# A change to a kernel

A Trainium2 kernel in raw Bass. Each change is traced through the code before it is run; then its result is given, and at the end why.

## The inputs

From the reference program:

~~~python
kernel_name = 'mk_decoder_postln_d1_seqx_r4_e0d5b6'
~~~

The reference program's inputs, by name, type and shape:

~~~text
x: float32 [2, 1024, 256]
ctx_1024: float32 [2, 77, 256]
mask_BxSxS2_ik1: int32 [2, 1024, 77]
L0_attn_Wq: float32 [256, 256]
L0_attn_Wk: float32 [256, 256]
L0_attn_Wv: float32 [256, 256]
L0_xattn_Wq: float32 [256, 256]
L0_xattn_bq: float32 [256]
L0_xattn_Wk: float32 [256, 256]
L0_xattn_bk: float32 [256]
L0_xattn_Wv: float32 [256, 256]
L0_xattn_bv: float32 [256]
L0_xattn_Wo: float32 [256, 256]
L0_xattn_bo: float32 [256]
L0_ffn_Wg: float32 [256, 8]
L0_ffn_bg: float32 [8]
L0_ffn_W1: float32 [8, 256, 512]
L0_ffn_b1: float32 [8, 512]
L0_ffn_W2: float32 [8, 512, 256]
L0_ffn_b2: float32 [8, 256]
L0_ffn_gamma: float32 [256]
L0_ffn_beta: float32 [256]
~~~

## The kernel

This version passes the check below. Parts that the changes do not touch are left out, as marked.

~~~python
from contextlib import ExitStack
import concourse.bass as bass
from concourse import mybir
ALU = mybir.AluOpType
ACT = mybir.ActivationFunctionType
AX_X = mybir.AxisListType.X
F32 = mybir.dt.float32
BF16 = mybir.dt.bfloat16
I32 = mybir.dt.int32
U32 = mybir.dt.uint32
P = 128
B, S, D = 2, 1024, 256
H, HD = 16, 16
SC = 77
NE, F = 8, 512
NT = B * S // P
C2 = D // P
TG = B * S // 512
GH = 4
NG = H // GH
NGRP = B * NG
KT = S // P
UNITS = 2 * NGRP
STEPS = KT * GH
VW = 32
PR = 8
# ... lines 27 to 32 stand in the diff
Q_BLOCKS = ((0, 0, 3), (48, 0, 2), (80, 0, 1))
K_BLOCKS = ((0, 0, 1), (16, 0, 1), (32, 0, 1), (48, 1, 1), (64, 1, 1), (80, 2, 1))
EC = 17
MASK_STEPS = 9
GATE_STEPS = 12
LATE = 17
LOADS = len(Q_BLOCKS) + len(K_BLOCKS)
FC = F // P
def build(nc, t):
    with ExitStack() as ctx:
        def sb(name, shape, dt=F32):
            return ctx.enter_context(nc.sbuf_tensor(name, shape, dt))
        def sem(name):
            return ctx.enter_context(nc.semaphore(name))
        bank = [ctx.enter_context(nc.psum_tensor(f"bank{i}", [P, 512], F32)) for i in range(4, 8)]
        quad = ctx.enter_context(nc.psum_tensor("quad", [P, 4, 512], F32))
        bank = [quad[:, i, :] for i in range(4)] + [b[:, :] for b in bank]
        scratch = {w: nc.dram_tensor(f"{w}_parts", (2 * B, 3, HD, 2 * GH * S), BF16, kind="Internal").ap()
                   for w in "qk"}
        ident = sb("ident", [P, P])
# ... lines 53 to 55 left out
        w_in = {n: sb(n, [P, C2, D]) for n in ("wq", "wk", "wv", "cwq", "cwk", "cwv", "cwo")}
        xres = sb("xres", [P, NT, D])
        attn = sb("attn", [P, 4, 4, 4, GH * HD])
        acc = attn[:, :, :, :, :].rearrange("p a k q c -> p (a k q c)").rearrange("p (n d) -> p n d", d=D)
        stats = sb("stats", [P, NT, 6])
        lnv = sb("lnv", [P, 8, NT])
# ... lines 62 to 71 stand in the diff
        bg = sb("bg", [P, NE])
        b1 = sb("b1", [P, NE, FC])
        one = sb("one", [P, 1])
        b1e = sb("b1e", [P, 2, FC])
        b2 = sb("b2", [NE, D])
        credit = sb("credit", [P, 8])
        first = ctx.enter_context(ExitStack())
        def sb1(name, shape, dt=F32):
            return first.enter_context(nc.sbuf_tensor(name, shape, dt))
# ... lines 81 to 85 left out
        v_all = sb1("v_all", [P, NGRP, KT, GH, VW])
        vslot = [sb1(f"vslot{i}", [P, KT, GH, VW]) for i in range(2)]
        probs = sb1("probs", [P, PR, 512])
        rowmax = sb1("rowmax", [P, 2, 16])
        negparts = sb1("negparts", [P, 2, 32], BF16)
        negrows = sb1("negrows", [32, 2, P], BF16)
# ... lines 92 to 107 stand in the diff
        x2l = sb("x2l", [P, C2, B * S], BF16)
        logits = sb("logits", [P, 4, NE])
        top = sb("top", [P, 4, 8])
        topi = sb("topi", [P, 4, 8], U32)
        topf = sb("topf", [P, 4, 8])
        gw = sb("gw", [P, 4, 4])
# ... lines 114 to 121 stand in the diff
        hh = sb("hh", [P, 2, FC, 512], BF16)
        hl = sb("hl", [P, 2, FC, 512], BF16)
        loaded = {n: sem(n) for n in ("w_loaded", "const_loaded", "x_loaded")}
        xT_loaded = [sem(f"xT_loaded{i}") for i in range(TG)]
        qk_ready, hi_done, rest_done, mid_done, parts_done = map(sem, ("qk_ready", "hi_done", "rest_done", "mid_done", "parts_done"))
        parts_stored = [sem(f"parts_stored{i}") for i in range(3)]
        v_ready, v_done, v_zeroed = sem("v_ready"), sem("v_done"), sem("v_zeroed")
        ones_set = sem("ones_set")
        stack_loaded = [sem(f"stack_loaded{i}") for i in range(2)]
        vslot_loaded = [sem(f"vslot_loaded{i}") for i in range(2)]
        max_ready, max_taken = sem("max_ready"), sem("max_taken")
        neg_hi, neg_parts, neg_turned, neg_rows = map(sem, ("neg_hi", "neg_parts", "neg_turned", "neg_rows"))
        neg_loaded = sem("neg_loaded")
        scores_ready, probs_ready, probs_used = map(sem, ("scores_ready", "probs_ready", "probs_used"))
        o_copied, o_turned, o_recip, o_normed = map(sem, ("o_copied", "o_turned", "o_recip", "o_normed"))
        out_stored = sem("out_stored")
        mask_loaded, mask_step, kbd_done = sem("mask_loaded"), sem("mask_step"), sem("kbd_done")
# ... lines 139 to 148 stand in the diff
        gates_done, gates_turned, gT_done, bias_ready, acc_set = map(sem, ("gates_done", "gates_turned", "gT_done", "bias_ready", "acc_set"))
        w_fetched = [sem("w1_fetched"), sem("w2_fetched")]
        out_done = sem("out_done")
        w_split = sem("w_split")
        h_ready, hid_done, hh_done, hl_done = map(sem, ("h_ready", "hid_done", "hh_done", "hl_done"))
        e_ready, e_added = sem("e_ready"), sem("e_added")
        block = ctx.enter_context(nc.Block())
        QK_JOBS, V_JOBS = 4 * TG, 2 * TG
        QK_BANK = [4 + n % 2 for n in range(QK_JOBS)]
        V_BANK = [6 + m % 2 for m in range(V_JOBS)]
# ... lines 159 to 161 left out
        def _(sp):
# ... lines 163 to 184 left out
            def store_parts(n):
# ... lines 186 to 188 left out
                for part in range(3):
                    layout = {"q": "d (h j s) -> h j d s", "k": "d (j h s) -> h j d s"}[w]
                    dst = scratch[w][b * 2 + half, part, :, :].rearrange(layout, h=2, s=512)[g % 2]
                    sp.dma_start(dst, parts[:, n % 3, part, :]).then_inc(parts_stored[n % 3], 16)
            def load_group(pair, slot):
                for row, part, n in Q_BLOCKS:
                    src = scratch["q"][bass.ds(pair, 1), part:part + n, :, :].rearrange("o r d (h g s) -> g (o r d) h s", h=2, g=2)[slot]
                    sp.dma_start(qstack[slot][row:row + n * HD, :, :, :].rearrange("p h j s -> p h (j s)"), src).then_inc(stack_loaded[slot], 16)
                for row, part, n in K_BLOCKS:
                    src = scratch["k"][bass.ds(pair, 1), part:part + n, :, :].rearrange("o r d (g s) -> g (o r d) s", g=2)[slot]
# ... lines 199 to 201 left out
            def load_negmax(rows_done, k1):
                slot, half = unit_slot(k1), k1 % 2
# ... lines 204 to 209 left out
            for i in range(3):
                sp.wait_ge(parts_stored[i], 48 * len(range(i, 8, 3)))
            sp.wait_ge(v_done, 4)
            load_group(0, 0)
            load_group(0, 1)
            for n in range(8, QK_JOBS):
                store_parts(n)
            load_negmax(1, 0)
# ... lines 218 to 223 stand in the diff
                    load_negmax(u + 2, k + 1)
                if k % 2 == 1 and not last:
                    sp.wait_ge(probs_used, u * STEPS + (STEPS + PR))
                    load_group(it + 1, unit_slot(k))
            with sp.Fori(0, 3) as it:
# ... lines 229 to 246 left out
        def _(pe):
# ... lines 248 to 342 left out
            def unit(it, k, last):
# ... lines 344 to 385 left out
                else:
                    pe.wait_ge(o_normed, u + 1)
                for qt in range(4):
                    tr = pe.transpose(bank[7][:, qt * P:qt * P + P], outT[:, qt * P:qt * P + P], ident[:, :])
                tr.then_inc(o_turned, 1)
            with pe.Fori(0, 3) as it:
                for k in range(4):
# ... lines 393 to 465 stand in the diff
                    for i in range(4):
                        tr = pe.transpose(bank[4 + c][:, i * P:i * P + P], x2[:, i, c * P:c * P + P], ident[:, :])
                    tr.then_inc(x2_turned, 1)
                pe.wait_ge(x2T_done, g * 2 + 2)
                for i in range(4):
                    for c in range(C2):
                        mm = pe.matmul(bank[6][:, i * NE:(i + 1) * NE], x2T[:, c, i * P:i * P + P], wg[:, c, :], start=(c == 0), stop=(c == C2 - 1))
                mm.then_inc(logits_ready, 1)
                pe.wait_ge(gates_done, g + 1)
                for i in range(4):
                    tr = pe.transpose(bank[7][0:NE, i * P:i * P + P], pick[:, 0, i, :], ident[:, :])
                tr.then_inc(gates_turned, 1)
                pe.wait_ge(gT_done, g + 1)
                for i in range(4):
                    mm = pe.matmul(bank[i // 2][:, (i % 2) * D:(i % 2 + 1) * D], gT[:, i, :], b2[:, :], start=True, stop=True)
# ... lines 481 to 483 left out
            def hidden(e, eo, g):
# ... lines 485 to 488 left out
                for fc in range(FC):
                    pe.wait_ge(hid_done, n * FC + fc + 1)
                    terms = [(w, x, c) for c in range(C2) for w, x in ((wh, x2h), (wh, x2l), (wl, x2h))]
                    for k, (w, x, c) in enumerate(terms):
                        mm = pe.matmul(bank[fc], w[:, c, fc * P:fc * P + P], x[:, c, tok], start=(k == 0), stop=(k == len(terms) - 1))
                    mm.then_inc(h_ready, 1)
            def output(e, eo, g):
# ... lines 496 to 498 left out
                for i in range(4):
                    pe.wait_ge(e_added, n * 4 + i + 1)
                    terms = [(a, w, fc) for fc in range(FC) for a, w in ((hh, wh), (hl, wh), (hh, wl))]
                    for k, (a, w, fc) in enumerate(terms):
                        mm = pe.matmul(bank[4 + i][:, 0:D], a[:, g % 2, fc, i * P:i * P + P], w[:, fc, :], start=(k == 0), stop=(k == len(terms) - 1))
# ... lines 504 to 516 left out
        def _(dve):
            def split(n):
                hi, mid, low = (parts[:, n % 3, i, :] for i in range(3))
                dve.wait_ge(hi_done, n + 1)
                dve.tensor_tensor(rest[:, n % 2, :], bank[QK_BANK[n]], hi, ALU.subtract).then_inc(rest_done, 1)
                dve.wait_ge(rest_done, n + 1)
                dve.tensor_copy(mid, rest[:, n % 2, :]).then_inc(mid_done, 1)
                dve.wait_ge(mid_done, n + 1)
                dve.tensor_tensor(low, rest[:, n % 2, :], mid, ALU.subtract).then_inc(parts_done, 1)
# ... lines 526 to 535 stand in the diff
                                  AX_X, ALU.max).then_inc(max_taken, 1)
            def negate(u, k):
                m, hi, low = rowmax[:, k % 2, :], negparts[:, k % 2, 0:16], negparts[:, k % 2, 16:32]
                dve.wait_ge(max_taken, u * 16 + 18)
                dve.tensor_scalar(hi, m, -1.0, None, ALU.mult).then_inc(neg_hi, 1)
                dve.wait_ge(neg_hi, u + 1)
                dve.scalar_tensor_tensor(low, m, -1.0, hi, ALU.mult, ALU.subtract).then_inc(neg_parts, 1)
# ... lines 543 to 545 left out
            for i in range(7):
                for u, p in (early[i * 3:i * 3 + 3] if i < 6 else early[18:]):
                    if (u, p) == (1, 0):
                        negate(0, 0)
# ... lines 550 to 555 stand in the diff
                    for p in range(AHEAD, 16):
                        reduce_max(u + 1, k + 1, p)
                    negate(u + 1, k + 1)
# ... lines 559 to 564 stand in the diff
                dve.wait_ge(o_recip, u + 1)
                inv = rden[:, :].rearrange("p (q j o) -> p q j o", q=4, o=1).to_broadcast([P, 4, GH, HD])
                dst = attn[:, bass.ds(it, 1), k, :, :].rearrange("p o q (j d) -> p (o q) j d", d=HD)
                dve.tensor_tensor(dst, sums[:, :, :, 0:HD], inv, ALU.mult).then_inc(o_normed, 1)
            with dve.Fori(0, 3) as it:
                for k in range(4):
# ... lines 571 to 670 stand in the diff
                    norm_tile(x2[:, i, :], g * 4 + i).then_inc(x2_done, 1)
                for c in range(C2):
                    dve.wait_ge(x2h_done, g * 2 + c + 1)
                    dve.tensor_tensor(x2l[:, c, bass.ds(g * 512, 512)], bank[4 + c], x2h[:, c, bass.ds(g * 512, 512)],
                                      ALU.subtract).then_inc(x2l_done, 1)
                steps = [0]
                def step(ins):
                    ins.then_inc(gate_step, 1)
                    steps[0] += 1
                    dve.wait_ge(gate_step, g * GATE_STEPS + steps[0])
# ... lines 681 to 733 left out
            def expert_pair(e, last):
                for k in range(2 * TG):
                    if k < 2 * TG - 1:
                        split_hidden(e, (k + 1) // TG, (k + 1) % TG)
                    elif not last:
                        split_hidden(e + 1, 0, 0)
                    add_expert(e, k // TG, k % TG)
            split_hidden(0, 0, 0)
            with dve.Fori(0, NE // 2 - 1) as e:
                expert_pair(e, False)
            expert_pair(NE // 2 - 1, True)
            dve.wait_ge(e_added, 4 * NE * TG + 4)
# ... lines 746 to 759 stand in the diff
        @block.scalar
        def _(act):
            def high(n):
# ... lines 763 to 765 left out
                act.activation(parts[:, n % 3, 0, :], bank[QK_BANK[n]], ACT.Copy).then_inc(hi_done, 1)
# ... lines 767 to 786 left out
            def exps(u, k, i):
# ... lines 788 to 790 left out
                act.activation(probs[:, i % PR, :], bank[4 + i % 2], ACT.Exp, scale=INV4).then_inc(probs_ready, 1)
            def unit(it, k):
# ... lines 793 to 796 left out
                act.wait_ge(o_turned, u + 1)
                act.activation(outT[:, :], bank[6], ACT.Copy).then_inc(o_copied, 1)
# ... lines 799 to 842 stand in the diff
                    act.activation(x2T[:, c, :], bank[4 + c], ACT.Copy).then_inc(x2T_done, 1)
                    act.activation(x2h[:, c, bass.ds(g * 512, 512)], bank[4 + c], ACT.Copy).then_inc(x2h_done, 1)
                act.wait_ge(gap_done, g + 1)
                act.activation(gw[:, :, 1], gw[:, :, 0], ACT.Exp).then_inc(gap_exp, 1)
            def relu(e, eo, g):
                n = (e * 2 + eo) * TG + g
                for fc in range(FC):
                    m = n * FC + fc
# ... lines 851 to 854 left out
                    act.activation(hid[:, fc, :], bank[fc], ACT.Relu, bias=b1e[:, eo, fc:fc + 1]).then_inc(hid_done, 1)
            with act.Fori(0, NE // 2) as e:
# ... lines 857 to 864 stand in the diff
            pool.wait_ge(v_zeroed, 1)
            pool.memset(v_all[:, :, :, :, HD + 1:VW], 0.0).then_inc(v_zeroed, 1)
# ... lines 867 to 870 left out
            pool.memset(credit[:, 0:1], 0.0).then_inc(max_taken, 2)
            pool.wait_ge(max_taken, 2)
            pool.memset(credit[:, 1:2], 0.0).then_inc(probs_ready, 2)
            pool.wait_ge(probs_ready, 2)
            pool.memset(credit[:, 2:3], 0.0).then_inc(probs_used, PR)
# ... lines 876 to 883 stand in the diff
                pool.wait_ge(s_, k_)
                pool.memset(credit[:, 4:5], 0.0).then_inc(ones_set, 1)
            count = [0]
            def step(ins):
                ins.then_inc(mask_step, 1)
# ... lines 889 to 899 stand in the diff
                    step(pool.tensor_tensor(kbd[:, b, half, :, :],
# ... lines 901 to 923 stand in the diff
                for k, (raw, w) in enumerate(((w1raw, w1), (w2raw, w2))):
                    pool.wait_ge(w_fetched[k], m * 16 + 16)
                    pool.tensor_tensor(w[eo][0][:, :, :], raw[:, :, :], one[:, :].rearrange("p (a b) -> p a b", a=1).to_broadcast(list(raw.shape)), ALU.mult).then_inc(w_split, 1)
                    if k == 0:
                        pool.tensor_copy(b1e[:, eo, :].rearrange("p (o c) -> p o c", o=1), b1[:, bass.ds(m, 1), :]).then_inc(w_split, 1)
                    pool.wait_ge(w_split, m * 5 + (2, 4)[k])
                    pool.tensor_tensor(w[eo][1][:, :, :], raw[:, :, :], w[eo][0][:, :, :], ALU.subtract).then_inc(w_split, 1)
# ... lines 931 to 936 stand in the diff
    from concourse.bass_utils import run_bass_kernel_spmd as run
    x = np.ascontiguousarray(inputs["x"]).reshape(B * S, D)
    def a(name):
        return np.ascontiguousarray(inputs[name])
    arrays = {
        "ctxT": np.ascontiguousarray(a("ctx_1024").reshape(B * SC, D).T), "mask": a("mask_BxSxS2_ik1").reshape(B * S, SC),
        "cwq": a("L0_xattn_Wq"), "cwk": a("L0_xattn_Wk"), "cwv": a("L0_xattn_Wv"), "cwo": a("L0_xattn_Wo"),
# ... lines 944 to 960 left out
~~~

## The check

Each version is built for the chip and then run in the instruction-level simulator with its race detector on. The run must end, and the outputs must be finite and agree with the reference within bounds. A version can fail by a data race, a semaphore race, a deadlock, NaN or inf, wrong values, a read of memory that it has not written, or a refusal by the build. The simulator fills memory that was never written with NaN and refuses most reads of bytes that still belong to an earlier tile. The race detector takes semaphore waits and drains, with what follows from them, as order. Queue order serves between TensorE's matmuls and transposes, except in the row-tile case below; on another engine it does not order a compute instruction's write after an earlier compute instruction's read, whatever the distance. It also counts as data races, when nothing orders them, two engines on one PSUM bank and 32-partition quadrant, reads included; two matmuls from different row tiles of one tiling mode into one bank and quadrant; and two Pool instructions in which different Q7 cores both read or both write the same 16 partitions, the cores being counted from each operand's start partition. A wait on an engine's compute instruction covers its earlier compute instructions. Most reads of SBUF or PSUM bytes last written under another tensor's name are refused, padding included.

## Change 1, to the kernel above

~~~diff
--- before.py
+++ after.py
@@ -27,6 +27,20 @@
 EPS = 1e-5
 INV4 = 0.25
 MASKED = -4.0e9
+NO_CAP = 3.0e38
+SR = 3
+HALF = H // 2
+VC = -(-HALF * SC // P)
+VROWS = [min(P, HALF * SC - c * P) for c in range(VC)]
+TURNS = [[(h, c) for c in range(VC - 1)] for h in range(2)] + [[(h, VC - 1) for h in range(2)]]
+V_RUNS = []
+for _h in range(HALF):
+    _s = 0
+    while _s < SC:
+        _r = _h * SC + _s
+        _n = min(SC - _s, P - _r % P)
+        V_RUNS.append((_h, _s, _n, _r // P, _r % P))
+        _s += _n
 MAXROW = 96
 KROWS = 98
 AHEAD = 6
@@ -62,10 +76,11 @@
         ctxT = sb("ctxT", [P, C2, B * SC])
         k2T = sb("k2T", [P, 2, B * SC])
         kbd = sb("kbd", [P, B, 2, 8, SC])
-        v2 = sb("v2", [SC, B, H, HD + 1])
+        v2 = sb("v2", [SC, B, D])
+        vbd = sb("vbd", [P, B, 2, VC, P])
         maski = sb("maski", [P, NT, SC], I32)
-        keep = sb("keep", [P, NT, SC])
-        fill = sb("fill", [P, NT, SC])
+        cap = sb("cap", [P, NT, SC])
+        power = sb("power", [P, NT])
         rows = {n: sb(f"{n}_row", [P, D]) for n in ("cbv", "cbo", "gamma", "beta")}
         cbq, cbk = sb("cbq", [P, 2]), sb("cbk", [P, 2])
         wg = sb("wg", [P, C2, NE])
@@ -92,16 +107,21 @@
         outT = sb1("outT", [P, 512])
         rden = sb1("rden", [P, 16])
         first.close()
-        x1 = sb("x1", [P, 4, D])
-        x1b = sb("x1b", [P, 4, D])
-        x1T = sb("x1T", [P, C2, 512])
-        q2T = sb("q2T", [P, 2, 512])
-        sc2 = sb("sc2", [P, 2, H, SC])
-        max2 = sb("max2", [P, 2, H])
-        pT = sb("pT", [SC, 2, H, P])
-        rden2 = sb("rden2", [P, H])
-        o2 = sb("o2", [P, 2, D])
-        o2T = sb("o2T", [P, C2, P])
+        w1raw = sb("w1raw", [P, C2, F])
+        w2raw = sb("w2raw", [P, FC, D])
+        second = ctx.enter_context(ExitStack())
+        def sb2(name, shape, dt=F32):
+            return second.enter_context(nc.sbuf_tensor(name, shape, dt))
+        x1 = sb2("x1", [P, 4, D])
+        x1T = sb2("x1T", [P, C2, 512])
+        q2T = sb2("q2T", [P, 2, 512])
+        sc2 = sb2("sc2", [P, SR, H, SC])
+        max2 = sb2("max2", [P, SR, H])
+        sum2 = sb2("sum2", [P, SR, H])
+        inv2 = sb2("inv2", [P, SR, H])
+        pT = sb2("pT", [P, 2, VC, 512])
+        o2T = sb2("o2T", [P, 2, 512])
+        second.close()
         x2 = sb("x2", [P, 4, D])
         x2T = sb("x2T", [P, C2, 512])
         x2h = sb("x2h", [P, C2, B * S], BF16)
@@ -114,8 +134,6 @@
         pick = sb("pick", [P, 2, 4, NE])
         gates = sb("gates", [P, NT, NE])
         gT = sb("gT", [NE, 4, P])
-        w1raw = sb("w1raw", [P, C2, F])
-        w2raw = sb("w2raw", [P, FC, D])
         w1 = [[sb(f"w1_{i}{j}", [P, C2, F], BF16) for j in "hl"] for i in range(2)]
         w2 = [[sb(f"w2_{i}{j}", [P, FC, D], BF16) for j in "hl"] for i in range(2)]
         hid = sb("hid", [P, 4, 512])
@@ -139,10 +157,11 @@
         cross_ready, k2_done, v2_done = sem("cross_ready"), sem("k2_done"), sem("v2_done")
         chain, y1_done, root_wanted, root_done = map(sem, ("chain", "y1_done", "root_wanted", "root_done"))
         x1_done, x1_turned, x1T_done, x1b_done = map(sem, ("x1_done", "x1_turned", "x1T_done", "x1b_done"))
+        v2_placed, v2_zeroed = sem("v2_placed"), sem("v2_zeroed")
         q2_ready, q2_done = sem("q2_ready"), sem("q2_done")
-        s2_ready, s2_taken, s2_filled, s2_max, s2_shifted, p2_done = map(sem, ("s2_ready", "s2_taken", "s2_filled", "s2_max", "s2_shifted", "p2_done"))
-        p2_turned, pT_act, pT_dve = sem("p2_turned"), sem("pT_act"), sem("pT_dve")
-        o2_ready, o2_recip, o2_done, o2_turned, o2T_done = map(sem, ("o2_ready", "o2_recip", "o2_done", "o2_turned", "o2T_done"))
+        s2_ready, s2_taken, s2_max, s2_shifted, p2_exp = map(sem, ("s2_ready", "s2_taken", "s2_max", "s2_shifted", "p2_exp"))
+        s2_summed, s2_recip, p2_done, p2_turned, pT_done = map(sem, ("s2_summed", "s2_recip", "p2_done", "p2_turned", "pT_done"))
+        o2_ready, o2T_done = sem("o2_ready"), sem("o2T_done")
         y2_ready, y2_done = sem("y2_ready"), sem("y2_done")
         x2_done, x2_turned, x2T_done, x2h_done, x2l_done = map(sem, ("x2_done", "x2_turned", "x2T_done", "x2h_done", "x2l_done"))
         logits_ready, gate_step, gap_done, gap_exp = map(sem, ("logits_ready", "gate_step", "gap_done", "gap_exp"))
@@ -218,6 +237,11 @@
             for i in range(3):
                 sp.wait_ge(parts_stored[i], 48 * len(range(i, QK_JOBS, 3)))
             sp.wait_ge(v_done, V_JOBS)
+            sp.wait_ge(v2_done, 1)
+            sp.wait_ge(v2_zeroed, 1)
+            for h, s0, n, c, row in V_RUNS:
+                sp.dma_start(vbd[row:row + n, :, :, c, h * HD:(h + 1) * HD].rearrange("p b h d -> p (b h) d"),
+                             v2[s0:s0 + n, :, :].rearrange("p b (h d) -> p (b h) d", h=2)[:, :, h * HD:(h + 1) * HD]).then_inc(v2_placed, 16)
             def sp_unit(it, k, last):
                 u = it * 4 + k
                 if not (last and k == 3):
@@ -393,73 +417,81 @@
                     unit(it, k, False)
             for k in range(4):
                 unit(3, k, True)
-            def cross_group(b, tt):
-                g = b * 2 + tt
+            def turn_x1(g):
                 pe.wait_ge(x1_done, g * 4 + 4)
-                pe.wait_ge(pT_act, g * 8 + 1)
-                pe.wait_ge(pT_dve, g * 8 + 1)
+                if g >= 2:
+                    pe.wait_ge(y2_done, g * 4 - 4)
                 for c in range(C2):
                     for i in range(4):
-                        tr = pe.transpose(bank[4 + c][:, i * P:i * P + P], x1[:, i, c * P:c * P + P], ident[:, :])
+                        tr = pe.transpose(bank[6 + c][:, i * P:i * P + P], x1[:, i, c * P:c * P + P], ident[:, :])
                     tr.then_inc(x1_turned, 1)
+            def project_q2(g):
                 pe.wait_ge(x1T_done, g * 2 + 2)
-                pe.wait_ge(o2_done, g * 4 + 1)
-                pe.wait_ge(y2_done, g * 4 + 1)
                 for half in range(2):
                     for c in range(C2):
                         mm = pe.matmul(bank[6 + half], w_in["cwq"][:, c, half * P:half * P + P], x1T[:, c, :], start=(c == 0), stop=(c == C2 - 1))
                     mm.then_inc(q2_ready, 1)
-                pe.wait_ge(q2_done, g * 2 + 2)
-                def scores2(i):
-                    n = g * 4 + i
-                    pe.wait_ge(s2_taken, n + 1)
-                    for e in range(4):
-                        mm = pe.matmul(bank[e][:, 0:4 * SC], q2T[:, e // 2, i * P:i * P + P],
-                                       kbd[:, bass.ds(b, 1), e // 2, 4 * (e % 2):4 * (e % 2) + 4, :].rearrange("p o h s -> p (o h s)"),
-                                       start=True, stop=True)
-                    mm.then_inc(s2_ready, 1)
-                def values2(i):
-                    n = g * 4 + i
-                    pe.wait_ge(p2_done, n + 1)
-                    for q in range(4):
-                        if q < 2:
-                            pe.wait_ge((pT_act, pT_dve)[q], n * 2 + 1)
-                        else:
-                            pe.wait_ge((pT_act, pT_dve)[q - 2], n * 2 + 2)
-                        for j in range(4):
-                            tr = pe.transpose(bank[4 + q % 2][0:SC, j * P:j * P + P], sc2[:, (4 * tt + i) % 2, 4 * q + j, :], ident[:, :])
-                        tr.then_inc(p2_turned, 1)
-                    pe.wait_ge(pT_act, n * 2 + 3)
-                    pe.wait_ge(pT_dve, n * 2 + 3)
-                    pe.wait_ge(o2_done, n + 1)
-                    for h in range(H):
-                        mm = pe.matmul(bank[6][:, h * (HD + 1):(h + 1) * (HD + 1)], pT[:, i % 2, h, :],
-                                       v2[:, bass.ds(b, 1), h, :].rearrange("p o c -> p (o c)"), start=True, stop=True)
+            def scores2(n):
+                g, i = n // 4, n % 4
+                if i == 0:
+                    pe.wait_ge(q2_done, g * 2 + 2)
+                if n:
+                    pe.wait_ge(s2_taken, n)
+                for e in range(4):
+                    mm = pe.matmul(bank[e][:, 0:4 * SC], q2T[:, e // 2, i * P:i * P + P],
+                                   kbd[:, g // 2, e // 2, 4 * (e % 2):4 * (e % 2) + 4, :].rearrange("p h s -> p (h s)"),
+                                   start=True, stop=True)
+                mm.then_inc(s2_ready, 1)
+            def turn_probs(n):
+                pe.wait_ge(p2_done, n + 1)
+                for j, chunks in enumerate(TURNS):
+                    m = 3 * n + j
+                    if m >= 2:
+                        pe.wait_ge(pT_done, m - 1)
+                    for k, (half, c) in enumerate(chunks):
+                        flat = sc2[:, n % SR, half * HALF:(half + 1) * HALF, :].rearrange("p h s -> p (h s)")
+                        tr = pe.transpose(bank[4 + m % 2][0:VROWS[c], k * P:k * P + P], flat[:, c * P:c * P + VROWS[c]], ident[:, :])
+                    tr.then_inc(p2_turned, 1)
+            def values2(g):
+                pe.wait_ge(pT_done, 12 * g + 12)
+                pe.wait_ge(q2_done, min(2 * g + 4, 2 * TG))
+                if g:
+                    pe.wait_ge(y2_done, 4 * g)
+                for half in range(2):
+                    for c in range(VC):
+                        mm = pe.matmul(bank[6 + half], vbd[0:VROWS[c], g // 2, half, c, :], pT[0:VROWS[c], half, c, :],
+                                       start=(c == 0), stop=(c == VC - 1))
                     mm.then_inc(o2_ready, 1)
-                def project2(i):
-                    n = g * 4 + i
-                    pe.wait_ge(o2_done, n + 2)
-                    pe.wait_ge(y2_done, n + 1)
+            def project_o2(g):
+                pe.wait_ge(o2T_done, g * 2 + 2)
+                for i in range(4):
                     for c in range(C2):
-                        tr = pe.transpose(bank[7][:, c * P:c * P + P], o2[:, i % 2, c * P:c * P + P], ident[:, :])
-                    tr.then_inc(o2_turned, 1)
-                    pe.wait_ge(o2T_done, n + 1)
-                    for c in range(C2):
-                        mm = pe.matmul(bank[7][:, D:2 * D], o2T[:, c, :], w_in["cwo"][:, c, :], start=(c == 0), stop=(c == C2 - 1))
+                        mm = pe.matmul(bank[6 + i // 2][:, (i % 2) * D:(i % 2 + 1) * D], o2T[:, c, i * P:i * P + P], w_in["cwo"][:, c, :],
+                                       start=(c == 0), stop=(c == C2 - 1))
                     mm.then_inc(y2_ready, 1)
-                scores2(0)
-                for i in range(4):
-                    if i < 3:
-                        scores2(i + 1)
-                    values2(i)
-                    if i:
-                        project2(i - 1)
-                project2(3)
+            turn_x1(0)
+            project_q2(0)
             pe.wait_ge(mask_step, MASK_STEPS)
-            with pe.Fori(0, B) as b:
-                for tt in range(2):
-                    cross_group(b, tt)
-            pe.wait_ge(y2_done, NT + 1)
+            pe.wait_ge(v2_placed, 16 * len(V_RUNS))
+            scores2(0)
+            scores2(1)
+            for n in range(NT):
+                g, i = n // 4, n % 4
+                if i == 2 and g < TG - 1:
+                    project_q2(g + 1)
+                if i < 2:
+                    scores2(n + 2)
+                turn_probs(n)
+                if i == 1 and g < TG - 1:
+                    turn_x1(g + 1)
+                if i == 2 and n + 2 < NT:
+                    scores2(n + 2)
+                if i == 3:
+                    values2(g)
+                    if n + 2 < NT:
+                        scores2(n + 2)
+                    project_o2(g)
+            pe.wait_ge(y2_done, NT)
             with pe.Fori(0, TG) as g:
                 pe.wait_ge(x2_done, g * 4 + 4)
                 for c in range(C2):
@@ -526,10 +558,8 @@
             for n in range(QK_JOBS - 4):
                 split(n)
             dve.wait_ge(cross_ready, 2)
-            dve.tensor_tensor(v2[:, :, :, 0:HD].rearrange("p b h d -> p b h d"),
-                              bank[7][0:SC, :].rearrange("p (b h d) -> p b h d", b=B, d=HD),
-                              rows["cbv"][0:SC, :].rearrange("p (o h d) -> p o h d", o=1, d=HD).to_broadcast([SC, B, H, HD]),
-                              ALU.add).then_inc(v2_done, 1)
+            dve.tensor_tensor(v2[:, :, :], bank[7][0:SC, :].rearrange("p (b d) -> p b d", b=B),
+                              rows["cbv"][0:SC, :].rearrange("p (o d) -> p o d", o=1).to_broadcast([SC, B, D]), ALU.add).then_inc(v2_done, 1)
             def reduce_max(u, k, p):
                 dve.wait_ge(max_ready, u * 16 + p + 1)
                 dve.tensor_reduce(rowmax[:, k % 2, p:p + 1], quad[:, 2 * (p % 2):2 * (p % 2) + 2, :].rearrange("p a n -> p (a n)"),
@@ -550,6 +580,55 @@
                     reduce_max(u, u, p)
                 if i < 4:
                     split(QK_JOBS - 4 + i)
+            links = [0]
+            def mark(ins):
+                ins.then_inc(chain, 1)
+                links[0] += 1
+                return links[0]
+            def link(ins):
+                dve.wait_ge(chain, mark(ins))
+            roots = [0]
+            MEAN, VAR, RSTD, T0, T1, ROOT = range(6)
+            def moments(lo, hi):
+                row = [lnv[:, i, lo:hi] for i in range(8)]
+                me, ve, mo, vo = (stats[:, lo:hi, i] for i in (1, 2, 4, 5))
+                dve.tensor_tensor(row[T1], ve, vo, ALU.add).then_inc(chain, 1)
+                dve.tensor_tensor(row[MEAN], me, mo, ALU.add).then_inc(chain, 1)
+                links[0] += 2
+                link(dve.tensor_tensor(row[T0], me, mo, ALU.subtract))
+                dve.tensor_scalar(row[MEAN], row[MEAN], 0.5, None, ALU.mult).then_inc(chain, 1)
+                dve.tensor_tensor(row[T0], row[T0], row[T0], ALU.mult).then_inc(chain, 1)
+                links[0] += 2
+                link(dve.tensor_scalar(row[T1], row[T1], 1.0 / D, EPS, ALU.mult, ALU.add))
+                dve.scalar_tensor_tensor(row[VAR], row[T0], 0.25, row[T1], ALU.mult, ALU.add).then_inc(root_wanted, 1)
+                roots[0] += 1
+                dve.wait_ge(root_done, roots[0])
+                link(dve.tensor_tensor(row[T0], row[ROOT], row[ROOT], ALU.mult))
+                link(dve.scalar_tensor_tensor(row[T0], row[T0], -0.5, row[VAR], ALU.mult, ALU.mult))
+                link(dve.scalar_tensor_tensor(row[RSTD], row[T0], 1.5, row[ROOT], ALU.add, ALU.mult))
+            def add_attention(tiles):
+                marks = {}
+                for n in list(tiles) + [None]:
+                    if n is not None:
+                        b, h, q = n // 8, n // 4 % 2, n % 4
+                        xv = xres[:, n, :].rearrange("p (g f c) -> p g f c", g=2, f=2)
+                        marks[n] = mark(dve.tensor_tensor(xv, xv, attn_v[:, b, h, q], ALU.add))
+                    for m in [m for m in marks if n is None or m < n]:
+                        dve.wait_ge(chain, marks.pop(m))
+                        bn = dve.bn_stats(stats[:, m, :], xres[:, m, :])
+                return bn
+            attn_v = attn[:, :, :, :, :].rearrange("p (b g) (f h) q c -> p b h q g f c", b=B, h=2)
+            def norm_tile(out, n, src=xres):
+                return dve.tensor_scalar(out, src[:, bass.ds(n, 1), :].rearrange("p o d -> p (o d)"),
+                                         lnv[:, MEAN, bass.ds(n, 1)], lnv[:, RSTD, bass.ds(n, 1)], ALU.subtract, ALU.mult)
+            def norm_x1(g):
+                if g:
+                    dve.wait_ge(x1_turned, g * 2)
+                    dve.wait_ge(x1b_done, g)
+                for i in range(4):
+                    n = g * 4 + i
+                    dve.tensor_scalar(x1[:, i, :], xres[:, n, :], lnv[:, MEAN, n:n + 1], lnv[:, RSTD, n:n + 1],
+                                      ALU.subtract, ALU.mult).then_inc(x1_done, 1)
             def unit(it, k, last):
                 u = it * 4 + k
                 if not (last and k == 3):
@@ -559,6 +638,13 @@
                 if not (last and k + 2 > 3):
                     for p in range(AHEAD):
                         reduce_max(u + 2, k + 2, p)
+                if last and k == 3:
+                    dve.wait_ge(loaded["x_loaded"], 16 * (LATE + 1))
+                    dve.wait_ge(v_done, V_JOBS)
+                    dve.wait_ge(o_normed, 2 * KT // 2 + 1)
+                    link(add_attention(range(KT)))
+                    moments(0, KT)
+                    norm_x1(0)
                 sums = bank[7].rearrange("p (q j c) -> p q j c", q=4, c=VW)
                 dve.wait_ge(o_turned, u + 2)
                 dve.reciprocal(rden[:, :].rearrange("p (q j) -> p q j", q=4), sums[:, :, :, HD]).then_inc(o_recip, 1)
@@ -571,100 +657,53 @@
                     unit(it, k, False)
             for k in range(4):
                 unit(3, k, True)
-            links = [0]
-            def link(ins):
-                ins.then_inc(chain, 1)
-                links[0] += 1
-                dve.wait_ge(chain, links[0])
-            roots = [0]
-            MEAN, VAR, RSTD, T0, T1, ROOT = range(6)
-            def moments():
-                row = [lnv[:, i, :] for i in range(8)]
-                me, ve, mo, vo = (stats[:, :, i] for i in (1, 2, 4, 5))
-                link(dve.tensor_tensor(row[T0], me, mo, ALU.add))
-                link(dve.tensor_scalar(row[MEAN], row[T0], 0.5, None, ALU.mult))
-                link(dve.tensor_tensor(row[T0], me, mo, ALU.subtract))
-                link(dve.tensor_tensor(row[T0], row[T0], row[T0], ALU.mult))
-                link(dve.tensor_tensor(row[T1], ve, vo, ALU.add))
-                link(dve.tensor_scalar(row[T1], row[T1], 1.0 / D, EPS, ALU.mult, ALU.add))
-                dve.scalar_tensor_tensor(row[VAR], row[T0], 0.25, row[T1], ALU.mult, ALU.add).then_inc(root_wanted, 1)
-                roots[0] += 1
-                dve.wait_ge(root_done, roots[0])
-                link(dve.reciprocal(row[T0], row[ROOT]))
-                link(dve.tensor_tensor(row[T0], row[VAR], row[T0], ALU.mult))
-                link(dve.tensor_tensor(row[T0], row[T0], row[ROOT], ALU.add))
-                link(dve.reciprocal(row[T0], row[T0]))
-                link(dve.tensor_scalar(row[RSTD], row[T0], 2.0, None, ALU.mult))
-            attn_v = attn[:, :, :, :, :].rearrange("p (b g) (f h) q c -> p b h q g f c", b=B, h=2)
-            dve.wait_ge(loaded["x_loaded"], 16 * (LATE + 1))
-            dve.wait_ge(o_normed, UNITS + 1)
+            def take(n):
+                dve.wait_ge(s2_ready, n + 1)
+                if n >= SR:
+                    dve.wait_ge(p2_turned, 3 * (n - SR) + 3)
+                dve.tensor_tensor(sc2[:, n % SR, :, :].rearrange("p (e h) s -> p e h s", e=4),
+                                  quad[:, :, 0:4 * SC].rearrange("p e (h s) -> p e h s", s=SC),
+                                  cap[:, n:n + 1, :].rearrange("p o (u s) -> p o u s", u=1).to_broadcast([P, 4, 4, SC]),
+                                  ALU.min).then_inc(s2_taken, 1)
+                dve.wait_ge(s2_taken, n + 1)
+                dve.tensor_reduce(max2[:, n % SR, :], sc2[:, n % SR, :, :], AX_X, ALU.max).then_inc(s2_max, 1)
+            def sums(n):
+                dve.wait_ge(p2_exp, n + 1)
+                dve.tensor_reduce(sum2[:, n % SR, :], sc2[:, n % SR, :, :], AX_X, ALU.add).then_inc(s2_summed, 1)
+                dve.wait_ge(s2_summed, n + 1)
+                dve.reciprocal(inv2[:, n % SR, :], sum2[:, n % SR, :]).then_inc(s2_recip, 1)
+            def residual2(g):
+                dve.wait_ge(x1b_done, g + 1)
+                for i in range(5):
+                    n = 4 * g + i
+                    if i < 4:
+                        dve.wait_ge(y2_ready, n + 1)
+                        dve.tensor_tensor(xres[:, n, :], bank[6 + i // 2][:, (i % 2) * D:(i % 2 + 1) * D], xres[:, n, :], ALU.add).then_inc(y2_done, 1)
+                    if i:
+                        dve.wait_ge(y2_done, n)
+                        bn = dve.bn_stats(stats[:, n - 1, :], xres[:, n - 1, :])
+                return bn
             dve.wait_ge(mask_step, MASK_STEPS)
+            take(0)
+            take(1)
+            sums(0)
             for n in range(NT):
-                b, h, q = n // 8, n // 4 % 2, n % 4
-                link(dve.tensor_tensor(xres[:, n, :].rearrange("p (g f c) -> p g f c", g=2, f=2),
-                                       xres[:, n, :].rearrange("p (g f c) -> p g f c", g=2, f=2), attn_v[:, b, h, q], ALU.add))
-                link(dve.bn_stats(stats[:, n, :], xres[:, n, :]))
-            moments()
-            def norm_tile(out, n, src=xres):
-                return dve.tensor_scalar(out, src[:, bass.ds(n, 1), :].rearrange("p o d -> p (o d)"),
-                                         lnv[:, MEAN, bass.ds(n, 1)], lnv[:, RSTD, bass.ds(n, 1)], ALU.subtract, ALU.mult)
-            def cross_group(b, tt):
-                g = b * 2 + tt
-                dve.wait_ge(x1b_done, g + 1)
-                for i in range(4):
-                    norm_tile(x1[:, i, :], g * 4 + i).then_inc(x1_done, 1)
-                def take(i):
-                    n = g * 4 + i
-                    dve.wait_ge(s2_ready, n + 1)
-                    dve.wait_ge(p2_turned, n * 4 + 4)
-                    dve.tensor_tensor(sc2[:, i % 2, :, :].rearrange("p (e h) s -> p e h s", e=4),
-                                      quad[:, :, 0:4 * SC].rearrange("p e (h s) -> p e h s", s=SC),
-                                      keep[:, bass.ds(n, 1), :].rearrange("p o (u s) -> p o u s", u=1).to_broadcast([P, 4, 4, SC]),
-                                      ALU.mult).then_inc(s2_taken, 1)
-                def rowmax2(i):
-                    n = g * 4 + i
-                    dve.wait_ge(s2_filled, n + 1)
-                    dve.tensor_reduce(max2[:, i % 2, :], sc2[:, i % 2, :, :], AX_X, ALU.max).then_inc(s2_max, 1)
-                def copy_turned(i):
-                    n = g * 4 + i
-                    dve.wait_ge(o2_ready, n + 1)
-                    for q in (1, 3):
-                        dve.wait_ge(p2_turned, n * 4 + q + 1 + 8)
-                        dve.tensor_copy(pT[:, i % 2, 4 * q:4 * q + 4, :].rearrange("p h q -> p (h q)"), bank[5][0:SC, :]).then_inc(pT_dve, 1)
-                def normalise2(i):
-                    n = g * 4 + i
-                    dve.wait_ge(o2_ready, n + 3)
-                    o = bank[6][:, 0:H * (HD + 1)].rearrange("p (h c) -> p h c", c=HD + 1)
-                    dve.reciprocal(rden2[:, :], o[:, :, HD]).then_inc(o2_recip, 1)
-                    dve.wait_ge(o2_recip, n + 1)
-                    dve.tensor_tensor(o2[:, i % 2, :].rearrange("p (h d) -> p h d", d=HD), o[:, :, 0:HD],
-                                      rden2[:, :].rearrange("p (h o) -> p h o", o=1).to_broadcast([P, H, HD]), ALU.mult).then_inc(o2_done, 1)
-                def residual2(i):
-                    n = g * 4 + i
-                    dve.wait_ge(y2_ready, n + 1)
-                    dve.wait_ge(x1b_done, g + 2)
-                    dve.tensor_tensor(xres[:, bass.ds(n, 1), :].rearrange("p o d -> p (o d)"), bank[7][:, D:2 * D], x1b[:, i, :],
-                                      ALU.add).then_inc(y2_done, 1)
-                take(0)
-                rowmax2(0)
-                for i in range(4):
-                    if i < 3:
-                        take(i + 1)
-                    copy_turned(i)
-                    if i < 3:
-                        rowmax2(i + 1)
-                    normalise2(i)
-                    if i:
-                        residual2(i - 1)
-                residual2(3)
-            with dve.Fori(0, B) as b:
-                for tt in range(2):
-                    cross_group(b, tt)
-            dve.wait_ge(y2_done, NT + 1)
-            for n in range(NT):
-                bn = dve.bn_stats(stats[:, n, :], xres[:, n, :])
-            link(bn)
-            moments()
+                g, i = n // 4, n % 4
+                if n + 1 < NT:
+                    sums(n + 1)
+                if n + 2 < NT:
+                    take(n + 2)
+                if i == 0 and g:
+                    residual2(g - 1)
+                if n < 4:
+                    bn = add_attention(range(KT + 2 * n, KT + 2 * n + 2))
+                    if n == 3:
+                        link(bn)
+                        moments(KT, NT)
+                if i == 0 and g < TG - 1:
+                    norm_x1(g + 1)
+            link(residual2(TG - 1))
+            moments(0, NT)
             with dve.Fori(0, TG) as g:
                 dve.wait_ge(x2_turned, g * 2 + 1)
                 for i in range(4):
@@ -746,14 +785,14 @@
             for n in range(NT):
                 bn = dve.bn_stats(stats[:, n, :], acc[:, n, :])
             link(bn)
-            moments()
+            moments(0, NT)
             for n in range(NT):
                 link(dve.tensor_scalar(acc[:, n, :], acc[:, n, :], lnv[:, MEAN, n:n + 1], lnv[:, RSTD, n:n + 1], ALU.subtract, ALU.mult))
                 link(dve.tensor_tensor(acc[:, n, :], acc[:, n, :], rows["gamma"][:, :], ALU.mult))
                 link(dve.tensor_tensor(acc[:, n, :], acc[:, n, :], rows["beta"][:, :], ALU.add))
                 link(dve.tensor_tensor(acc[:, n, :], acc[:, n, :], xres[:, n, :], ALU.add))
                 link(dve.bn_stats(stats[:, n, :], acc[:, n, :]))
-            moments()
+            moments(0, NT)
             for n in range(NT):
                 dve.tensor_scalar(acc[:, n, :], acc[:, n, :], lnv[:, MEAN, n:n + 1], lnv[:, RSTD, n:n + 1],
                                   ALU.subtract, ALU.mult).then_inc(out_done, 1)
@@ -799,44 +838,53 @@
             with act.Fori(0, 4) as it:
                 for k in range(4):
                     unit(it, k)
-            def root(k):
-                act.wait_ge(root_wanted, k)
-                act.activation(lnv[:, 5, :], lnv[:, 1, :], ACT.Sqrt).then_inc(root_done, 1)
-            root(1)
-            def cross_group(b, tt):
-                g = b * 2 + tt
+            def exp2(n):
+                act.wait_ge(s2_shifted, n + 1)
+                act.activation(sc2[:, n % SR, :, :], sc2[:, n % SR, :, :], ACT.Exp, scale=INV4).then_inc(p2_exp, 1)
+            def keep_turned(n):
+                g, i = n // 4, n % 4
+                if i == 0 and g:
+                    act.wait_ge(o2_ready, 2 * g)
+                for j, chunks in enumerate(TURNS):
+                    m = 3 * n + j
+                    act.wait_ge(p2_turned, m + 1)
+                    (half, c), k = chunks[0], len(chunks)
+                    rows_ = VROWS[c]
+                    dst = pT[0:rows_, half, c:c + k, i * P:i * P + P] if j < 2 else pT[0:rows_, :, c, i * P:i * P + P]
+                    act.activation(dst, bank[4 + m % 2][0:rows_, 0:k * P].rearrange("p (k q) -> p k q", q=P), ACT.Copy).then_inc(pT_done, 1)
+            def keep_x1T(g):
                 for c in range(C2):
                     act.wait_ge(x1_turned, g * 2 + c + 1)
-                    act.activation(x1T[:, c, :], bank[4 + c], ACT.Copy).then_inc(x1T_done, 1)
+                    if g:
+                        act.wait_ge(q2_ready, g * 2)
+                    act.activation(x1T[:, c, :], bank[6 + c], ACT.Copy).then_inc(x1T_done, 1)
+            def keep_q2(g):
                 for half in range(2):
                     act.wait_ge(q2_ready, g * 2 + half + 1)
+                    if g:
+                        act.wait_ge(s2_ready, g * 4)
                     act.activation(q2T[:, half, :], bank[6 + half], ACT.Identity, bias=cbq[:, half:half + 1]).then_inc(q2_done, 1)
-                def exp2(i):
-                    n = g * 4 + i
-                    act.wait_ge(s2_shifted, n + 1)
-                    act.activation(sc2[:, i % 2, :, :], sc2[:, i % 2, :, :], ACT.Exp, scale=INV4).then_inc(p2_done, 1)
-                def copy_turned(i):
-                    n = g * 4 + i
-                    act.wait_ge(o2_ready, n + 1)
-                    for q in (0, 2):
-                        act.wait_ge(p2_turned, n * 4 + q + 1 + 8)
-                        act.activation(pT[:, i % 2, 4 * q:4 * q + 4, :].rearrange("p h q -> p (h q)"), bank[4][0:SC, :], ACT.Copy).then_inc(pT_act, 1)
-                def copy_o(i):
-                    n = g * 4 + i
-                    act.wait_ge(o2_turned, n + 1)
-                    act.activation(o2T[:, :, :].rearrange("p c q -> p (c q)"), bank[7][:, 0:D], ACT.Copy).then_inc(o2T_done, 1)
-                exp2(0)
-                for i in range(4):
-                    copy_turned(i)
-                    if i < 3:
-                        exp2(i + 1)
-                    if i:
-                        copy_o(i - 1)
-                copy_o(3)
-            with act.Fori(0, B) as b:
-                for tt in range(2):
-                    cross_group(b, tt)
-            root(2)
+            def keep_o2(g):
+                for half in range(2):
+                    act.wait_ge(o2_ready, g * 2 + half + 1)
+                    if g:
+                        act.wait_ge(y2_ready, g * 4)
+                    act.activation(o2T[:, half, :], bank[6 + half], ACT.Copy).then_inc(o2T_done, 1)
+            keep_x1T(0)
+            keep_q2(0)
+            exp2(0)
+            exp2(1)
+            for n in range(NT):
+                g, i = n // 4, n % 4
+                if i == 2 and g < TG - 1:
+                    keep_q2(g + 1)
+                keep_turned(n)
+                if i == 1 and g < TG - 1:
+                    keep_x1T(g + 1)
+                if i == 3:
+                    keep_o2(g)
+                if n + 2 < NT:
+                    exp2(n + 2)
             with act.Fori(0, TG) as g:
                 for c in range(C2):
                     act.wait_ge(x2_turned, g * 2 + c + 2)
@@ -857,8 +905,6 @@
                 for eo in range(2):
                     for g in range(TG):
                         relu(e, eo, g)
-            root(3)
-            root(4)
         @block.gpsimd
         def _(pool):
             pool.memset(v_all[:, :, :, :, HD:HD + 1], 1.0).then_inc(v_zeroed, 1)
@@ -876,8 +922,8 @@
             pool.wait_ge(probs_used, PR)
             pool.wait_ge(loaded["const_loaded"], 16)
             pool.tensor_copy(ident16[:, :], ident[:, :]).then_inc(ones_set, 1)
-            for i, (s_, k_) in enumerate(((o_copied, 1), (o_turned, 1), (o_normed, 1), (x1b_done, 1), (pT_act, 1), (pT_dve, 1), (o2_done, 1),
-                           (y2_done, 1), (s2_taken, 1), (p2_turned, 8), (o2_ready, 2), (x2_turned, 1), (hid_done, FC),
+            for i, (s_, k_) in enumerate(((o_copied, 1), (o_turned, 1), (o_normed, 1), (x2_turned, 1),
+                           (hid_done, FC),
                            (e_added, 4), (e_ready, EC), (hl_done, FC))):
                 pool.wait_ge(ones_set, 3 + i)
                 pool.memset(credit[:, 3:4], 0.0).then_inc(s_, k_)
@@ -889,11 +935,12 @@
                 count[0] += 1
                 pool.wait_ge(mask_step, count[0])
             pool.wait_ge(mask_loaded, 16)
-            step(pool.memset(v2[:, :, :, HD:HD + 1], 1.0))
             step(pool.memset(one[:, :], 1.0))
-            step(pool.tensor_scalar(fill[:, :, :], maski[:, :, :], 0.0, MASKED, ALU.is_equal, ALU.mult))
-            step(pool.tensor_scalar(keep[:, :, :], maski[:, :, :], 0.0, -1.0, ALU.is_equal, ALU.mult))
-            step(pool.tensor_scalar(keep[:, :, :], keep[:, :, :], 1.0, None, ALU.add))
+            step(pool.memset(power[:, :], -0.5))
+            step(pool.memset(vbd[:, :, :, :, :], 0.0))
+            pool.memset(credit[:, 5:6], 0.0).then_inc(v2_zeroed, 1)
+            step(pool.tensor_scalar(cap[:, :, :], maski[:, :, :], 0.0, -NO_CAP, ALU.is_equal, ALU.mult))
+            step(pool.tensor_scalar(cap[:, :, :], cap[:, :, :], NO_CAP, MASKED, ALU.add, ALU.add))
             pool.wait_ge(k2_done, 1)
             for b in range(B):
                 for half in range(2):
@@ -901,23 +948,39 @@
                                             k2T[:, half, b * SC:(b + 1) * SC].rearrange("p (o s) -> p o s", o=1).to_broadcast([P, 8, SC]),
                                             block8[:, :].rearrange("p (h o) -> p h o", o=1).to_broadcast([P, 8, SC]), ALU.mult))
             assert count[0] == MASK_STEPS
-            def cross_group(b, tt):
-                g = b * 2 + tt
+            def root(k, lo, hi):
+                pool.wait_ge(root_wanted, k)
+                pool.tensor_tensor(lnv[:, 5, lo:hi], lnv[:, 1, lo:hi], power[:, lo:hi], ALU.pow).then_inc(root_done, 1)
+            def add_bias2(g):
                 pool.wait_ge(x1_done, g * 4 + 4)
-                pool.wait_ge(y2_done, g * 4 + 1)
-                pool.tensor_tensor(x1b[:, :, :], x1[:, :, :], rows["cbo"][:, :].rearrange("p (o d) -> p o d", o=1).to_broadcast([P, 4, D]),
+                pool.tensor_tensor(xres[:, 4 * g:4 * g + 4, :], x1[:, :, :], rows["cbo"][:, :].rearrange("p (o d) -> p o d", o=1).to_broadcast([P, 4, D]),
                                    ALU.add).then_inc(x1b_done, 1)
-                for i in range(4):
-                    n = g * 4 + i
-                    sc = sc2[:, i % 2, :, :]
-                    pool.wait_ge(s2_taken, n + 2)
-                    pool.tensor_tensor(sc, sc, fill[:, bass.ds(n, 1), :].to_broadcast([P, H, SC]), ALU.add).then_inc(s2_filled, 1)
-                    pool.wait_ge(s2_max, n + 1)
-                    pool.tensor_tensor(sc, sc, max2[:, i % 2, :].rearrange("p (h o) -> p h o", o=1).to_broadcast([P, H, SC]),
-                                       ALU.subtract).then_inc(s2_shifted, 1)
-            with pool.Fori(0, B) as b:
-                for tt in range(2):
-                    cross_group(b, tt)
+            def over_heads(v):
+                return v.rearrange("p (h o) -> p h o", o=1).to_broadcast([P, H, SC])
+            def shift(n):
+                pool.wait_ge(s2_max, n + 1)
+                sc = sc2[:, n % SR, :, :]
+                pool.tensor_tensor(sc, sc, over_heads(max2[:, n % SR, :]), ALU.subtract).then_inc(s2_shifted, 1)
+            def divide(n):
+                pool.wait_ge(s2_recip, n + 1)
+                sc = sc2[:, n % SR, :, :]
+                pool.tensor_tensor(sc, sc, over_heads(inv2[:, n % SR, :]), ALU.mult).then_inc(p2_done, 1)
+            root(1, 0, KT)
+            add_bias2(0)
+            shift(0)
+            shift(1)
+            divide(0)
+            for n in range(NT):
+                g, i = n // 4, n % 4
+                if n + 1 < NT:
+                    divide(n + 1)
+                if n + 2 < NT:
+                    shift(n + 2)
+                if n == 3:
+                    root(2, KT, NT)
+                if i == 0 and g < TG - 1:
+                    add_bias2(g + 1)
+            root(3, 0, NT)
             def split_weights(e, eo):
                 m = e * 2 + eo
                 pool.wait_ge(e_ready, m * 16 + (EC - 16))
@@ -931,6 +994,8 @@
             with pool.Fori(0, NE // 2) as e:
                 for eo in range(2):
                     split_weights(e, eo)
+            root(4, 0, NT)
+            root(5, 0, NT)
 def kernel(**inputs):
     import numpy as np
     import concourse.bacc as bacc
~~~

### Trace

1. Hunks in order.
   - Constants: `NO_CAP`, `SR`, `VC`, `VROWS`, `TURNS`, `V_RUNS`.
   - Buffers: `v2` reshaped, `vbd` added, `cap` replaces `keep`/`fill`, `power` added. `w1raw`/`w2raw` move to just after `first.close()`. `x1`, `x1T`, `q2T`, `sc2`, `max2`, `sum2`, `inv2`, `pT`, `o2T` go in a scope `second`, closed before `x2`.
   - Semaphores: `v2_placed`, `v2_zeroed`, `p2_exp`, `s2_summed`, `s2_recip`, `pT_done` are new.
   - SP: 16-row-block copies `v2` to `vbd`.
   - PE: cross attention unrolled over 16 tiles. x1 transposes, q2, values and projection use banks 6 and 7, probabilities banks 4 and 5, scores banks 0 to 3.
   - DVE: `moments(lo, hi)`, `add_attention` and `norm_x1` are defined earlier, and batch 0's share runs inside the last `unit`. `take`, `sums`, `residual2` are new.
   - ACT: `root` removed; copies and exps reordered.
   - Pool: credits cut, mask steps changed, `root` by `ALU.pow`, plus `shift` and `divide`.

2. Mask steps. `one`, `power`, `vbd`, `cap`, `cap` make 5, plus 4 for `kbd`, so 9 = `MASK_STEPS`. For a masked key `cap` is -3e38 + 3e38 - 4e9 = -4e9; for a kept one it is about 3e38. `ALU.min` against the score leaves a kept score unchanged. The values are finite.

3. `vbd`. `VC` is ceil(616/128) = 5 and `VROWS` is 128 four times, then 104. Does SP copy before the zeroing? `step(pool.memset(vbd...))` waits for its own completion before the memset that raises `v2_zeroed`, and SP waits for `v2_zeroed` and `v2_done`. Each run writes its own rows and 16 columns. PE waits `v2_placed` for 16 × `len(V_RUNS)`, the sum of every copy, so no partial count can pass. Closed.

4. `moments`. The Newton step is r(1.5 - 0.5·v·r²) from r = v^-0.5. T0 = r², then -0.5·T0·VAR, then (T0 + 1.5)·ROOT, which is correct. `root_wanted` reaches 1 and 2 for the halves, 3 for the full set, then 4 and 5; Pool's roots carry the same numbers. Each dependent DVE step has a `link`, and the three unlinked starts are covered by the following `link`, whose wait counts them. The Trainium skill does not say whether Pool takes `pow`; nothing printed refuses it.

5. Batch 0 attention inside `unit(3, 3, True)`. `2 * KT // 2 + 1` is 9: one credit plus units 0 to 7, which are `it` 0 and 1, the slices `b=0` reads. For tiles 8 to 15 the old wait on `UNITS + 1` is gone. Does anything order unit 15's write to `attn` before `add_attention(8..9)`? `take(0)` comes after it on DVE and waits `s2_taken` 1, its own increment, which covers earlier DVE instructions. That read is ordered.

6. `x1` lies over the closed `first` region, at bytes 8192 to 12287 of it, and is now written before unit 15 ends. What stands there is in lines 81 to 85, left out. The added `v_done` wait concerns the projection jobs; no finding rests on this place.

7. The removed waits on PE. The old `cross_group` started its transposes after `x1_done`, and DVE raised `x1_done` only after `dve.wait_ge(o_normed, UNITS + 1)`. Its transposes went to banks 4 and 5. The new `turn_x1` writes `bank[6 + c]`, hence bank 7 for c = 1. Who last reads bank 7?
   - PE `unit(3, 3, True)`, u = 15: transposes into `bank[7]`, then `tr.then_inc(o_turned, 1)`, giving 17 with the credit.
   - DVE `unit(3, 3, True)`: first `add_attention(range(KT))`, `moments(0, KT)`, `norm_x1(0)`, which raises `x1_done` to 4. Only then `dve.wait_ge(o_turned, u + 2)`, that is 17; `reciprocal` from `sums`, a view of `bank[7]`; wait `o_recip`; then `tensor_tensor` from `sums`, raising `o_normed` to 17.
   - PE after unit 15: `turn_x1(0)` waits `x1_done` for 4, skips the `g >= 2` wait, transposes four blocks into bank 6, then four into bank 7.

8. Can another wait hold PE back? The printed wait in PE's unit is `pe.wait_ge(o_normed, u + 1)`, 16 at u = 15, covering units 0 to 14. No left-out wait ahead of the last transposes could demand 17, since `o_normed` 17 needs `o_turned` 17, which those transposes raise. After `tr.then_inc(o_turned, 1)` the function ends, and `turn_x1(0)` is the next call. `x1_done` has no credit in Pool's printed list, and its four increments all precede DVE's bank 7 reads in queue order; a wait on them covers only earlier DVE instructions. The c = 0 transposes wait for nothing more. Thus PE's write of bank 7 hangs on `x1_done` 4 and DVE's two reads of it on `o_turned` 17, with no edge between them.

9. The same in real terms: after unit 15's transposes PE needs only four transposes into bank 6 before bank 7, while DVE starts a reciprocal, waits for it, then multiplies. The PSUM page of the Trainium skill says a TensorE write and a VectorE read on one bank and quadrant at once raise a collision. Overwriting also destroys unit 15's sums. `project_q2(0)` waits only `x1T_done`, so it brings no `o_normed` edge either.

10. Bank 6 at c = 0. ACT reads it in `act.activation(outT[:, :], bank[6], ACT.Copy)`, and PE's final transposes read `outT`, so they follow that copy. This bank is safe.

11. Later traffic, briefly. `turn_probs` waits `pT_done` for m - 1, freeing the bank of two turns before. `scores2(n)` waits `s2_taken` n, and `take(n)` for n ≥ 3 waits `p2_turned` 3(n-3)+3, the slot's last reader. `values2(g)` waits `q2_done` of the next group and `y2_done` 4g, so banks 6 and 7 are free. `turn_x1(1)` follows `project_q2(0)`, whose banks ACT drained before `scores2(0)` through `q2_done` 2. These hold.

12. Weighing. No deadlock was found: DVE's early work in unit 15 needs only loads, projections, unit 7 and Pool's root. The fault is bank 7 at the handover from unit 15 to `turn_x1(0)`, where the order once carried by `o_normed` through `x1_done` is lost. It is unordered on every schedule and precedes any output comparison. The expected result is a data race report between the PE transpose and the DVE reads of bank 7.

Verdict before the run: it fails with a data race (chance of passing: 6 in 100).

### Result

The version failed with a data race.

~~~text
PsumBankConflict: PSUM bank conflict (core 0): DVE READ(bank7) and the earlier PE WRITE(bank7) both use PSUM bank 3, partitions 0-31, and nothing orders them: the earlier instruction is PE instruction #1696 and engine DVE is only synchronized with PE instructions through #1688.
Prior Instruction I-2436 :  PE Matmult out=[dt.float32@bank7_set+384:[[512, 128], [1, 128]]] in=[dt.float32@ident_set:[[128, 128], [1, 128]], dt.float32@x1_set+896:[[1024, 128], [1, 128]]] start_tensor_calc=True stop_tensor_calc=True is_transpose=True tile_size=(128, 128) tile_position=(0, 0)  update:S[x1_turned]++1
Current Instruction I-5045 : DVE Reciprocal wait:S[o_turned]>=17 out=[dt.float32@rden_set:[[16, 128], [1, 16]]] in=[dt.float32@bank7_set+16:[[512, 128], [32, 16]]]  update:S[o_recip]++1
~~~

## Trying a fix

Step 7 found this. PE #1696 is the `c = 1`, `i = 3` transpose (`bank7`+384, `x1`+896); DVE's `o_turned` 17 reaches only #1688. `turn_x1(0)` needs `o_normed` 17. Step 11 missed a like slip: `residual2(3)` reads bank 6 while `project_o2(3)` still writes it.

~~~diff
--- before.py
+++ after.py
@@ -470,4 +470,5 @@
                                        start=(c == 0), stop=(c == C2 - 1))
                     mm.then_inc(y2_ready, 1)
+            pe.wait_ge(o_normed, UNITS + 1)
             turn_x1(0)
             project_q2(0)
@@ -678,5 +679,5 @@
                     n = 4 * g + i
                     if i < 4:
-                        dve.wait_ge(y2_ready, n + 1)
+                        dve.wait_ge(y2_ready, n + 2 - i % 2)
                         dve.tensor_tensor(xres[:, n, :], bank[6 + i // 2][:, (i % 2) * D:(i % 2 + 1) * D], xres[:, n, :], ALU.add).then_inc(y2_done, 1)
                     if i:
~~~

`UNITS + 1` is 17, raised by DVE's last read of bank 7 and needing only transposes PE has already issued, so no cycle arises. The second wait asks for 4g + 2, then 4g + 4: each bank's two projections are finished before DVE reads it, and `project_o2` waits for none of those reads. Buffers laid over the `first` region, partly in left-out lines, remain the main risk; a pass is more likely than not. Chance of passing: 72 in 100.

The patched version passed the check.

The pass confirms both waits together, not on a chip; no message reports the `residual2` fault, and its hunk was not tested alone. The cure holds the bank 6 transposes too, although only bank 7 needs the wait. "needing only transposes PE has already issued" is false: in `unit(3, 3, True)` DVE first runs `moments(0, KT)`, which waits for Pool's `root(1, 0, KT)`. No cycle follows, as that root waits on nothing later in PE. The word on left-out buffers was a guess.

## Why change 1 failed

The rule is in the check's text and the PSUM page: two engines on one bank and quadrant need order, even at different columns. In the earlier kernel DVE waited `o_normed` for `UNITS + 1` before it normalised x1, and the x1 transposes used banks 4 and 5.

The second fault falls under the same rule: a semaphore raised by the first of two projections says nothing of the second, in the same bank. Earlier, bank 7 held one tile's projection at a time, and `project2` waited `y2_done` before it wrote the bank again.

By that page, overlapping accesses on a chip raise `PSUM_COLLISION` and can return wrong data. Even without overlap, the x1 transposes may overwrite sums not yet read (not run).

The trace in hindsight. The forecast was right. Steps 7 and 8 decided it, and the message names their pair, settling whether a left-out wait helps.

Step 11 says "These hold" but never tests `residual2`. In `project_o2(3)`, `y2_ready` 13 covers only i = 0, while i = 1 may still be writing bank 6 as DVE reads it. Bank 7 has the same gap at 15. Earlier groups are ordered by `take(n + 2)`, whose `s2_ready` wait counts scores that PE issues after `project_o2`. The patched version waits for 14 and 16 instead.

Step 1's "16-row-block copies" is false: the first run has 77 rows and, for each batch and half, 16 columns. Step 1 also calls `take` and `residual2` new, but the old `cross_group` had functions of those names, which the change rewrote. Step 4's "three unlinked starts" is false: four instructions raise `chain` without `link`. Its doubt over `pow` on Pool is settled for this check: the patched version keeps it and passes. Step 6 left open what `x1` lies over, since those lines are left out; the patched version places it the same way.

To carry over. When work is hoisted above the last reads of a PSUM bank, check whether the semaphore it raises used to carry those reads' completion to the bank's next writer. Where two outputs share a bank and quadrant, check that the read of the first and the write of the second are ordered, one way or the other.
